# A change to a kernel

A Trainium2 kernel in Tile for eight cores. Each change is traced through the code before it is run; then its result is given, and at the end why.

## The inputs

From the reference program:

~~~python
kernel_name = 'mk_hybrid_d1_jaxref_r4_156df9'
~~~

The reference program's inputs, by name, type and shape, before any split over the cores:

~~~text
L0_attn_a_x: bfloat16 [2, 2048, 256]
L0_attn_a_Wq: bfloat16 [16, 256, 16]
L0_attn_a_Wk: bfloat16 [16, 256, 16]
L0_attn_a_Wv: bfloat16 [16, 256, 16]
L0_attn_b_in_proj_w: bfloat16 [8, 1024, 256]
L0_attn_b_conv_w: bfloat16 [8, 512, 1, 4]
L0_attn_b_conv_b: bfloat16 [8, 512]
L0_attn_b_out_proj_w: bfloat16 [8, 256, 512]
L0_attn_b_router_w1: bfloat16 [128, 256]
L0_attn_b_router_w2: bfloat16 [8, 128]
L0_ffn_weight: bfloat16 [256, 256]
~~~

## The kernel

This version passes the check below.

~~~python
from contextlib import ExitStack
import concourse.bass as bass
from concourse import mybir
from concourse.masks import make_identity
AF = mybir.ActivationFunctionType
OP = mybir.AluOpType
AX = mybir.AxisListType
F32 = mybir.dt.float32
BF = mybir.dt.bfloat16
I32 = mybir.dt.int32
ET = mybir.EngineType
EPS = 1e-5
S_SAFE = 75.0
RG = [list(range(8))]
NPRE = 16
ALL = ("core_a", "core_b", "hbm")
def input_shard_spec():
    return {
        "L0_attn_a_x": ("core_a", None, None),
        "L0_attn_a_Wq": (("core_b", "hbm"), None, None),
        "L0_attn_a_Wk": (("core_b", "hbm"), None, None),
        "L0_attn_a_Wv": (("core_b", "hbm"), None, None),
        "L0_attn_b_in_proj_w": (ALL, None, None),
        "L0_attn_b_out_proj_w": (ALL, None, None),
    }
def kernel(tc, ins, outs):
    nc = tc.nc
    x_d = ins["L0_attn_a_x"]
    out = outs[0]
    with ExitStack() as es:
        cst = es.enter_context(tc.sbuf_pool(name="cst", bufs=1))
        wk = es.enter_context(tc.sbuf_pool(name="wk", bufs=2))
        pS = es.enter_context(tc.psum_pool(name="pS", bufs=5))
        pO = es.enter_context(tc.psum_pool(name="pO", bufs=1))
        pW = es.enter_context(tc.psum_pool(name="pW", bufs=2))
        region = ExitStack()
        region.enter_context(tc.manual_schedule(engines={ET.PE, ET.Activation, ET.Pool, ET.DVE}))
        xs = cst.tile([128, 16, 256], BF, name="xs")
        xv = x_d[0].rearrange("(n p) d -> p n d", p=128)
        wqk = cst.tile([128, 2, 2, 4, 32], BF, name="wqk")
        nc.vector.memset(wqk[:], 0.0)
        wv = cst.tile([128, 4, 2, 16], BF, name="wv")
        zx = cst.tile([128, 16, 2, 4, 128], BF, name="zx")
        win_n = zx[:, 10:12].rearrange("p a b c t -> p (a b c t)").rearrange("p (o d) -> p o d", d=256)
        wout_n = zx[:, 12].rearrange("p b c t -> p (b c t)").rearrange("p (o d) -> p o d", d=512)
        wi_own = zx[:, 13:15].rearrange("p a b c t -> p (a b c t)")
        wo_own = zx[:, 15].rearrange("p b c t -> p (b c t)")
        wiall = cst.tile([128, 8, 2, 1024], BF, name="wiall")
        woall = cst.tile([128, 8, 4, 256], BF, name="woall")
        wf_n = cst.tile([128, 2, 256], BF, name="wf_n")
        w1_n = cst.tile([128, 256], BF, name="w1_n")
        cw_r = cst.tile([32, 512], BF, name="cw_r")
        cb_r = cst.tile([32, 128], BF, name="cb_r")
        w2_r = cst.tile([8, 128], BF, name="w2_r")
        xo = cst.tile([128, 4, 256], BF, name="xo")
        def load_qkv(eng, dst, nm):
            eng.dma_start(out=dst, in_=ins[nm].rearrange("h (k p) d -> p (h k) d", p=128))
        nc.sync.dma_start(out=xs[:, 0:2, :], in_=xv[:, 0:2, :])
        nc.scalar.dma_start(out=xs[:, 2:4, :], in_=xv[:, 2:4, :])
        nc.sync.dma_start(out=xs[:, 4:8, :], in_=xv[:, 4:8, :])
        for i, nm in enumerate(["L0_attn_a_Wq", "L0_attn_a_Wk"]):
            for k in range(2):
                nc.scalar.dma_start(out=wqk[:, i, k, :, 0:16], in_=ins[nm].rearrange("h (k p) d -> k p h d", p=128)[k])
        load_qkv(nc.scalar, wv[:].rearrange("p h k d -> p (h k) d"), "L0_attn_a_Wv")
        nc.sync.dma_start(out=xs[:, 8:12, :], in_=xv[:, 8:12, :])
        nc.sync.dma_start(out=xs[:, 12:16, :], in_=xv[:, 12:16, :])
        nc.sync.dma_start(out=win_n, in_=ins["L0_attn_b_in_proj_w"][0].rearrange("(o p) d -> p o d", p=128))
        nc.sync.dma_start(out=cw_r[:], in_=ins["L0_attn_b_conv_w"].rearrange("e (m p) o t -> (e m) (p o t)", p=128))
        nc.sync.dma_start(out=cb_r[:], in_=ins["L0_attn_b_conv_b"].rearrange("e (m p) -> (e m) p", p=128))
        nc.sync.dma_start(out=wout_n, in_=ins["L0_attn_b_out_proj_w"][0].rearrange("(o p) d -> p o d", p=128))
        nc.sync.dma_start(out=wf_n[:], in_=ins["L0_ffn_weight"].rearrange("(o p) d -> p o d", p=128))
        nc.sync.dma_start(out=w1_n[:], in_=ins["L0_attn_b_router_w1"][:, :])
        nc.sync.dma_start(out=w2_r[:], in_=ins["L0_attn_b_router_w2"][:, :])
        pid_s = nc.sync.partition_id()
        r_s = nc.sync.snap(pid_s % 4, min_val=0, max_val=3)
        for j in range(4):
            nc.sync.dma_start(out=xo[:, j, :], in_=x_d[0, bass.ds(r_s * 128 + 512 * j, 128), :])
        ident = cst.tile([128, 128], BF, name="ident")
        make_identity(nc, ident[:])
        identf = cst.tile([128, 128], F32, name="identf")
        nc.gpsimd.tensor_copy(identf[:], ident[:])
        mhalf = cst.tile([128, 4], F32, name="mhalf")
        nc.gpsimd.memset(mhalf[:], -0.5)
        vaug = cst.tile([128, 16, 4, 32], BF, name="vaug")
        nc.gpsimd.memset(vaug[:], 0.0)
        nc.gpsimd.memset(vaug[:, :, :, 16:17], 1.0)
        halo = cst.tile([128, 48 * 5], BF, name="halo")
        nc.gpsimd.memset(halo[:, 0:48], 0.0)
        onesm = cst.tile([128, 128], F32, name="onesm")
        nc.gpsimd.memset(onesm[:], 1.0)
        pid_g = nc.gpsimd.partition_id()
        hoff = nc.gpsimd.snap(pid_g * 6 + 18 + 24 * (((pid_g % 4) + 3) // 4), min_val=18, max_val=84)
        pid_v = nc.vector.partition_id()
        boff = nc.vector.snap((pid_v // 4) * 256, min_val=0, max_val=256)
        ones17 = cst.tile([128, 1], F32, name="ones17")
        nc.vector.tensor_reduce(ones17[:], ident[:].rearrange("p (h d) -> p h d", d=32)[:, :, 16], AX.X, OP.add)
        hselF = cst.tile([128, 4], F32, name="hselF")
        nc.vector.tensor_reduce(hselF[:], ident[:].rearrange("p (h d) -> p h d", d=32)[:, :, 0:16], AX.X, OP.add)
        hsel = cst.tile([128, 4], BF, name="hsel")
        nc.vector.tensor_copy(hsel[:], hselF[:])
        xhT = cst.tile([128, 2, 2048], BF, name="xhT")
        qT = cst.tile([128, 2048], BF, name="qT")
        kT = cst.tile([128, 2048], BF, name="kT")
        dg = [cst.tile([128, 4, 4, 128], BF, name=f"dg{e}") for e in range(8)]
        cwTb = cst.tile([128, 32, 4], BF, name="cwTb")
        cbT = cst.tile([128, 32], F32, name="cbT")
        tern = cst.tile([128, 2, 256], BF, name="tern")
        fscale = cst.tile([128, 1], F32, name="fscale")
        w1T = cst.tile([128, 2, 128], BF, name="w1T")
        w2T = cst.tile([128, 8], BF, name="w2T")
        hT = [cst.tile([128, 2, 131], BF, name=f"hT{j}") for j in range(4)]
        acc = [cst.tile([128, 256], F32, name=f"acc{j}") for j in range(4)]
        comb = [cst.tile([128, 8], F32, name=f"comb{j}") for j in range(4)]
        def wtile(shape, dt=F32, name="w"):
            return pW.tile(shape, dt, name=name, tag="w")
        def stile(shape, dt=F32, name="s"):
            return pS.tile(shape, dt, name=name, tag="s")
        def prep_conv():
            cwc = wk.tile([32, 4, 128], BF, name="cwc", bufs=1)
            nc.vector.tensor_copy(cwc[:], cw_r[:].rearrange("r (p t) -> r t p", t=4))
            yield
            pt = wtile([128, 1024], BF, "mt")
            for t in range(4):
                nc.tensor.transpose(pt[:, 32 * t:32 * t + 32], cwc[:, t, :], ident[0:32, 0:32])
            nc.tensor.transpose(pt[:, 128:160], cb_r[:], ident[0:32, 0:32])
            nc.vector.tensor_copy(cwTb[:].rearrange("p r t -> p t r"), pt[:, 0:128].rearrange("p (t r) -> p t r", t=4))
            nc.vector.tensor_copy(cbT[:], pt[:, 128:160])
        def prep_router():
            pt = wtile([128, 1024], BF, "rt")
            for k in range(2):
                nc.tensor.transpose(pt[:, 128 * k:128 * k + 128], w1_n[:, 128 * k:128 * k + 128], ident[:])
            nc.tensor.transpose(pt[:, 256:264], w2_r[:], ident[0:8, 0:8])
            nc.vector.tensor_copy(w1T[:].rearrange("p k o -> p (k o)"), pt[:, 0:256])
            nc.vector.tensor_copy(w2T[:], pt[:, 256:264])
        def prep_tern():
            wff = wf_n[:].rearrange("p k o -> p (k o)")
            asum = wk.tile([128, 1], F32, name="asum", bufs=1)
            nc.vector.tensor_reduce(asum[:], wff, AX.X, OP.add, apply_absolute_value=True)
            yield
            ps = wtile([128, 512], name="mf")
            nc.tensor.matmul(ps[:, 0:1], lhsT=onesm[:], rhs=asum[:], start=True, stop=True)
            yield
            nc.vector.tensor_scalar(fscale[:], ps[:, 0:1], 1.0 / 65536.0, EPS, OP.mult, OP.max)
            rs = wk.tile([128, 1], F32, name="rs", bufs=1)
            nc.vector.reciprocal(rs[:], fscale[:])
            wn = wk.tile([128, 512], BF, name="wn", bufs=1)
            nc.vector.tensor_scalar(wn[:], wff, rs[:, 0:1], -0.5, OP.mult, OP.is_lt)
            wp = wk.tile([128, 512], BF, name="wp", bufs=1)
            nc.vector.tensor_scalar(wp[:], wff, rs[:, 0:1], 0.5, OP.mult, OP.is_gt)
            nc.vector.tensor_tensor(wp[:], in0=wp[:], in1=wn[:], op=OP.subtract)
            yield 2
            pt = wtile([128, 1024], BF, "tt")
            for k in range(2):
                for o in range(2):
                    nc.tensor.transpose(pt[:, 256 * k + 128 * o:256 * k + 128 * o + 128], wp[:, 256 * o + 128 * k:256 * o + 128 * k + 128], ident[:])
            nc.vector.tensor_copy(tern[:].rearrange("p k o -> p (k o)"), pt[:, 0:512])
        def prep_diag(e, m):
            i0 = ident[:].unsqueeze(1).broadcast_to([128, 4, 128])
            i1 = cwTb[:, 4 * e + m, :].unsqueeze(2).broadcast_to([128, 4, 128])
            (nc.vector if m < 2 else nc.gpsimd).tensor_tensor(dg[e][:, m], in0=i0, in1=i1, op=OP.mult)
        def own_win(k):
            pt = wtile([128, 1024], BF, "wt")
            for o in range(8):
                nc.tensor.transpose(pt[:, 128 * o:128 * o + 128], win_n[:, o, 128 * k:128 * k + 128], ident[:])
            nc.vector.tensor_copy(wi_own[:, 1024 * k:1024 * k + 1024], pt[:])
        def own_wout():
            pt = wtile([128, 1024], BF, "wt")
            for m in range(4):
                for a in range(2):
                    nc.tensor.transpose(pt[:, 256 * m + 128 * a:256 * m + 128 * a + 128], wout_n[:, a, 128 * m:128 * m + 128], ident[:])
            nc.vector.tensor_copy(wo_own, pt[:])
        def gather(dst, src):
            with tc.collective(replica_groups=RG, shared_outs=[dst], sems=1) as cc:
                (recv,) = cc.sems
                cc.remote_dma_broadcast_einops(dst, src, remote_sem=recv, repeat="R p f -> S p R f")
                cc.wait_inc(recv, 16, acquire=[dst])
        def ln_stats(src):
            mv = wk.tile([128, 4, 2], F32, name="mv", bufs=4)
            st = wk.tile([128, 4, 6], F32, name="st", bufs=4)
            n = len(src)
            for i, s in enumerate(src):
                nc.vector.bn_stats(st[:, i, :], s)
            for i in range(n):
                nc.vector.bn_aggr(mv[:, i, :], st[:, i, :])
            rstd = wk.tile([128, 4], F32, name="rstd", bufs=4)
            nc.gpsimd.tensor_scalar(rstd[:, 0:n], mv[:, 0:n, 1], EPS, None, OP.add)
            nc.gpsimd.tensor_tensor(rstd[:, 0:n], in0=rstd[:, 0:n], in1=mhalf[:, 0:n], op=OP.pow)
            return mv, rstd
        def ln_apply(dst, src, stats, i=0):
            mv, rstd = stats
            nc.vector.tensor_scalar(dst, src, mv[:, i, 0:1], rstd[:, i:i + 1], OP.subtract, OP.mult)
        nq = pO.tile([128, 2, 4, 16], F32, name="nq", tag="o")
        pj = {}
        def p_stats(c):
            pj[c, "st"] = ln_stats([xs[:, 4 * c + i, :] for i in range(4)])
        def p_norm(c):
            xh = zx[:, 4 + c].rearrange("p b c t -> p (b c t)").rearrange("p (i d) -> p i d", d=256)
            for i in range(4):
                ln_apply(xh[:, i, :], xs[:, 4 * c + i, :], pj[c, "st"], i)
            pj[c, "xh"] = xh
        def p_tr(c):
            xh = pj[c, "xh"]
            pt = stile([128, 2, 512], BF, "xtp")
            for i in range(4):
                for k in range(2):
                    nc.tensor.transpose(pt[:, k, 128 * i:128 * i + 128], xh[:, i, 128 * k:128 * k + 128], ident[:])
            nc.scalar.copy(xhT[:, :, 512 * c:512 * c + 512], pt[:])
        def p_qkv(c):
            sl = slice(512 * c, 512 * c + 512)
            pp = []
            for i in range(2):
                ps = stile([128, 512], F32, "qkp")
                for k in range(2):
                    nc.tensor.matmul(ps[:], lhsT=wqk[:, i, k, :, :].rearrange("p h d -> p (h d)"), rhs=xhT[:, k, sl], start=(k == 0), stop=(k == 1))
                pp.append(ps)
            ps = stile([128, 512], F32, "vp")
            for i in range(4):
                for k in range(2):
                    nc.tensor.matmul(ps[:, 64 * i:64 * i + 64], lhsT=xhT[:, k, 512 * c + 128 * i:512 * c + 128 * i + 128], rhs=wv[:, :, k, :], start=(k == 0), stop=(k == 1))
            pj[c, "v"] = ps
            qs, ks = (zx[:, c, i].rearrange("p m t -> p (m t)") for i in range(2))
            pj[c, "sq"] = (qs, ks)
            if c < 3:
                nc.scalar.copy(qT[:, sl], pp[0][:])
                nc.scalar.activation(kT[:, sl], pp[1][:], AF.Identity, bias=ones17[:, 0:1])
                nc.gpsimd.tensor_tensor(qs, in0=qT[:, sl], in1=qT[:, sl], op=OP.mult)
                nc.gpsimd.tensor_tensor(ks, in0=kT[:, sl], in1=kT[:, sl], op=OP.mult)
            else:
                nc.scalar.activation(qs, pp[0][:], AF.Square)
                nc.vector.tensor_copy(qT[:, sl], pp[0][:])
                nc.scalar.activation(ks, pp[1][:], AF.Square)
                nc.scalar.activation(kT[:, sl], pp[1][:], AF.Identity, bias=ones17[:, 0:1])
        def p_dve(c):
            nc.vector.tensor_copy(vaug[:, 4 * c:4 * c + 4, :, 0:16], pj[c, "v"][:, 0:256].rearrange("p (i h d) -> p i h d", i=4, h=4))
        def p_nq(c):
            for i in range(2):
                for a in range(4):
                    nc.tensor.matmul(nq[:, i, :, 4 * c + a], lhsT=pj[c, "sq"][i][:, 128 * a:128 * a + 128], rhs=hsel[:], start=True, stop=True)
        def guard():
            mx = wk.tile([128, 8], F32, name="mx", bufs=1)
            nc.vector.tensor_reduce(mx[:], nq[:].rearrange("p a h n -> p (a h) n"), AX.X, OP.max)
            ps = wtile([128, 512], name="gp")
            for i in range(2):
                nc.tensor.matmul(ps[0:4, 128 * i:128 * i + 128], lhsT=mx[:, 4 * i:4 * i + 4], rhs=identf[:], start=True, stop=True)
            m2 = wk.tile([4, 2], F32, name="m2", bufs=1)
            nc.vector.tensor_reduce(m2[:], ps[0:4, 0:256].rearrange("p (a t) -> p a t", a=2), AX.X, OP.max)
            pr = wk.tile([4, 1], F32, name="pr", bufs=1)
            nc.vector.tensor_tensor(pr[:], in0=m2[:, 0:1], in1=m2[:, 1:2], op=OP.mult)
            nc.vector.tensor_scalar(pr[:], pr[:], 16.0 * S_SAFE * S_SAFE, None, OP.is_le)
            ps2 = wtile([128, 512], name="gp2")
            nc.tensor.matmul(ps2[0:1, 0:1], lhsT=pr[:], rhs=onesm[0:4, 0:1], start=True, stop=True)
            flag = cst.tile([1, 1], I32, name="flag")
            nc.vector.tensor_copy(flag[:], ps2[0:1, 0:1])
            return flag
        def true_max():
            mask = wk.tile([128, 128], F32, name="mask", bufs=1)
            nc.gpsimd.memset(mask[:], 0.0)
            nc.gpsimd.affine_select(out=mask[:], in_=mask[:], pattern=[[-1, 128]], compare_op=OP.is_ge, fill=-3.0e38, base=0, channel_multiplier=1)
            for qt in range(16):
                mm = wk.tile([128, 128], BF, name="mmx")
                nc.vector.memset(mm[:], 0.0)
                for h in range(4):
                    nk = (qt + 1) * 128
                    pm = wk.tile([128, 5], F32, name="pm")
                    np_ = 0
                    for k0 in range(0, nk, 512):
                        w = min(512, nk - k0)
                        ps = pS.tile([128, 512], F32, name="fs", tag="s")
                        nc.tensor.matmul(ps[:, 0:w], lhsT=qT[32 * h:32 * h + 16, 128 * qt:128 * qt + 128], rhs=kT[32 * h:32 * h + 16, k0:k0 + w], start=True, stop=True, tile_position=(32 * h, 0))
                        wf_ = w - 128 if k0 + w == nk else w
                        if wf_ > 0:
                            nc.vector.tensor_reduce(pm[:, np_:np_ + 1], ps[:, 0:wf_], AX.X, OP.max)
                            np_ += 1
                        if k0 + w == nk:
                            dd = wk.tile([128, 128], F32, name="dd")
                            nc.vector.tensor_tensor(dd[:], in0=ps[:, wf_:w], in1=mask[:], op=OP.add)
                            nc.vector.tensor_reduce(pm[:, np_:np_ + 1], dd[:], AX.X, OP.max)
                            np_ += 1
                    m1 = wk.tile([128, 1], F32, name="m1")
                    nc.vector.tensor_reduce(m1[:], pm[:, 0:np_], AX.X, OP.max)
                    nc.vector.tensor_scalar(mm[:, 32 * h + 16:32 * h + 17], m1[:], -1.0, None, OP.mult)
                ps = pS.tile([128, 512], F32, name="fm", tag="s")
                nc.tensor.matmul(ps[:, 0:128], lhsT=mm[:], rhs=ident[:], start=True, stop=True)
                sl = slice(128 * qt, 128 * qt + 128)
                nc.vector.tensor_tensor(qT[:, sl], in0=qT[:, sl], in1=ps[:, 0:128], op=OP.add)
        ot = {}
        ptile = {}
        last_exp = [None]
        def scores(j, kt):
            q0 = 512 * j
            c0 = max(0, kt * 128 - q0)
            w = 512 - c0
            ss = []
            for h in range(4):
                s = stile([128, 512])
                nc.tensor.matmul(s[:, 0:w], lhsT=kT[32 * h:32 * h + 17, 128 * kt:128 * kt + 128], rhs=qT[32 * h:32 * h + 17, q0 + c0:q0 + 512], start=True, stop=True, tile_position=(32 * h, 0))
                ss.append(s)
            for h in range(4):
                p = wk.tile([128, 512], BF, name="p", bufs=12)
                last_exp[0] = nc.scalar.activation(p[:, 0:w], ss[h][:, 0:w], AF.Exp, scale=0.25)
                if kt * 128 >= q0:
                    nc.gpsimd.affine_select(out=p[:, 0:128], in_=p[:, 0:128], pattern=[[1, 128]], compare_op=OP.is_ge, fill=0.0, base=0, channel_multiplier=-1)
                ptile[j, kt, h] = p
        def pv(j, kt):
            if kt == 0:
                ot[j] = pO.tile([128, 512], F32, name="ot", tag="o")
            c0 = max(0, kt * 128 - 512 * j)
            for h in range(4):
                p = ptile.pop((j, kt, h))
                nc.tensor.matmul(ot[j][32 * h:32 * h + 32, c0:512], lhsT=vaug[:, kt, h, :], rhs=p[:, 0:512 - c0], start=(kt == 0), stop=(kt == 4 * j + 3), tile_position=(0, 32 * h), skip_group_check=True)
        def transp(dst, src, ev=None):
            pt = wtile([128, 2, 128], BF, "tp")
            for k in range(2):
                nc.tensor.transpose(pt[:, k, :], src[:, 128 * k:128 * k + 128], ident[:])
            (ev or nc.vector.tensor_copy)(dst, pt[:])
        def ffn_mm(xnT, x1, dst):
            ps = wtile([128, 512], name="fp")
            for k in range(2):
                nc.tensor.matmul(ps[:, 0:256], lhsT=xnT[:, k, :], rhs=tern[:, k, :], start=(k == 0), stop=(k == 1))
            nc.vector.scalar_tensor_tensor(dst, in0=ps[:, 0:256], scalar=fscale[:, 0:1], in1=x1, op0=OP.mult, op1=OP.add)
        ready = set()
        def chain(j):
            oT = wk.tile([128, 512], BF, name="oT")
            nc.vector.tensor_copy(oT[:], ot[j][:])
            yield
            pt = wtile([128, 4, 4, 32], BF, "op")
            for qb in range(4):
                nc.tensor.transpose(pt[:, qb].rearrange("t h d -> t (h d)"), oT[:, 128 * qb:128 * qb + 128], ident[:])
            ov = pt[:].rearrange("t s h d -> t (s h) d")
            rd = wk.tile([128, 16], F32, name="rd")
            nc.vector.reciprocal(rd[:], ov[:, :, 16])
            snd = wk.tile([128, 8, 64], BF, name="snd")
            nc.vector.tensor_tensor(snd[:, 0:4, :].rearrange("t s (h d) -> t (s h) d", h=4), in0=ov[:, :, 0:16], in1=rd[:].unsqueeze(2).broadcast_to([128, 16, 16]), op=OP.mult)
            nc.vector.tensor_copy(snd[:, 4:8, :], snd[:, 0:4, :])
            yield
            ev = wk.tile([128, 8, 64], BF, name="ev")
            with tc.collective(replica_groups=RG, shared_outs=[ev[:]], sems=1) as cc:
                (recv,) = cc.sems
                cc.remote_dma_broadcast_einops(ev[:], snd[:], remote_sem=recv, rearrange="R p S f -> S p R f")
                cc.wait_inc(recv, 16, acquire=[ev[:]])
            yield 4
            x1 = wk.tile([128, 256], F32, name="x1")
            nc.vector.tensor_tensor(x1[:], in0=ev[:].rearrange("t r f -> t (r f)")[:, bass.ds(boff, 256)], in1=xo[:, j, :], op=OP.add)
            st = ln_stats([x1[:]])
            yield 3
            xn = wk.tile([128, 256], BF, name="xn", bufs=3)
            ln_apply(xn[:], x1[:], st)
            yield
            xnT = wk.tile([128, 2, 128], BF, name="xnT")
            transp(xnT[:], xn)
            yield
            ffn_mm(xnT, x1[:], acc[j][:])
            st = ln_stats([acc[j][:]])
            yield 3
            h = wk.tile([128, 256], BF, name="xn", bufs=3)
            ln_apply(h[:], acc[j][:], st)
            yield
            transp(hT[j][:, :, 3:131], h)
            hs = wk.tile([128, 6], BF, name="hs")
            nc.vector.tensor_copy(hs[:].rearrange("p (k t) -> p k t", k=2), hT[j][:, :, 128:131])
            yield
            hv = halo[:, 48 * (j + 1):48 * (j + 2)].rearrange("p (r f) -> p r f", r=8)
            gather(hv, hs[:])
            ps = wtile([128, 512], name="rp")
            for k in range(2):
                nc.tensor.matmul(ps[:, 0:128], lhsT=w1T[:, k, :], rhs=hT[j][:, k, 3:131], start=(k == 0), stop=(k == 1))
            rt = wk.tile([128, 128], BF, name="rt")
            nc.scalar.activation(rt[:], ps[:, 0:128], AF.Tanh, scale=0.5)
            yield 2
            rh = wk.tile([128, 128], BF, name="rh")
            nc.vector.scalar_tensor_tensor(rh[:], in0=rt[:], scalar=1.0, in1=ps[:, 0:128], op0=OP.add, op1=OP.mult)
            nc.gpsimd.tensor_copy(hT[j][:, :, 0:3], halo[:, bass.ds(hoff + 48 * j, 6)].rearrange("p (k t) -> p k t", k=2))
            ready.add(j)
            yield
            lp = wtile([128, 512], name="lp")
            nc.tensor.matmul(lp[:, 0:8], lhsT=rh[:], rhs=w2T[:], start=True, stop=True)
            lg = wk.tile([128, 8], F32, name="lg")
            nc.vector.tensor_copy(lg[:], lp[:, 0:8])
            m8 = wk.tile([128, 8], F32, name="m8")
            nc.vector.max(m8[:], lg[:])
            nb = wk.tile([128, 1], F32, name="nb")
            nc.vector.tensor_scalar(nb[:], m8[:, 0:1], m8[:, 1:2], -0.25, OP.add, OP.mult)
            yield 2
            tt = wk.tile([128, 8], F32, name="tt")
            nc.scalar.activation(tt[:], lg[:], AF.Tanh, bias=nb[:, 0:1], scale=0.5)
            yield 3
            t2 = wk.tile([128, 8], F32, name="t2")
            nc.vector.tensor_scalar(t2[:], tt[:], 1.0, 0.5, OP.add, OP.mult)
            nc.vector.scalar_tensor_tensor(comb[j][:], in0=lg[:], scalar=m8[:, 1:2], in1=t2[:], op0=OP.is_ge, op1=OP.mult)
        def zxu(j, e):
            return zx[:, 8 * j + e]
        def mm_z(ps, c0, j, e, m):
            for k in range(2):
                nc.tensor.matmul(ps[:, c0:c0 + 128], lhsT=wiall[:, e, k, 128 * m:128 * m + 128], rhs=hT[j][:, k, 3:131], start=(k == 0), stop=(k == 1))
        def mm_x(ps, c0, j, e, m):
            for k in range(2):
                nc.tensor.matmul(ps[:, c0:c0 + 131], lhsT=wiall[:, e, k, 512 + 128 * m:640 + 128 * m], rhs=hT[j][:, k, 0:131], start=(k == 0), stop=(k == 1))
        pxb = {}
        def pre_z(j, e):
            ps = wtile([128, 512], name="zp")
            for m in range(4):
                mm_z(ps, 128 * m, j, e, m)
            nc.vector.tensor_copy(zxu(j, e)[:, 0].rearrange("p m t -> p (m t)"), ps[:])
        def pre_x(j, e, mp):
            if mp == 0:
                pxb[j, e] = wk.tile([128, 4, 131], BF, name="pxb", bufs=2)
            xb = pxb[j, e]
            ps = wtile([128, 512], name="xp")
            for a in range(2):
                mm_x(ps, 131 * a, j, e, 2 * mp + a)
            nc.vector.tensor_copy(xb[:, 2 * mp:2 * mp + 2, :].rearrange("p a t -> p (a t)"), ps[:, 0:262])
        def pre_c(j, e):
            xb = pxb[j, e]
            ps = wtile([128, 512], name="cp")
            for m in range(4):
                for t in range(4):
                    nc.tensor.matmul(ps[:, 128 * m:128 * m + 128], lhsT=dg[e][:, m, t, :], rhs=xb[:, m, t:t + 128], start=(t == 0), stop=(t == 3))
            nc.vector.tensor_tensor(zxu(j, e)[:, 1], in0=ps[:].rearrange("p (m t) -> p m t", m=4), in1=cbT[:, 4 * e:4 * e + 4].unsqueeze(2).broadcast_to([128, 4, 128]), op=OP.add)
        def y_mm(j, e, g):
            ps = wtile([128, 512], name="yp")
            for m in range(4):
                nc.tensor.matmul(ps[:, 0:256], lhsT=g[m], rhs=woall[:, e, m, :], start=(m == 0), stop=(m == 3))
            nc.vector.scalar_tensor_tensor(acc[j][:], in0=ps[:, 0:256], scalar=comb[j][:, e:e + 1], in1=acc[j][:], op0=OP.mult, op1=OP.add)
        def fin_pre(j, e):
            zf = zxu(j, e).rearrange("p a m t -> p (a m t)")
            nc.scalar.activation(zf, zf, AF.Silu)
            z4 = zxu(j, e)
            nc.vector.tensor_tensor(z4[:, 0], in0=z4[:, 0], in1=z4[:, 1], op=OP.mult)
            return lambda: y_mm(j, e, [z4[:, 0, m, :] for m in range(4)])
        def d_x(j, e):
            xb = wk.tile([128, 4, 131], BF, name="xb", bufs=3)
            for mp in range(2):
                ps = stile([128, 512], name="dx")
                for a in range(2):
                    mm_x(ps, 131 * a, j, e, 2 * mp + a)
                (nc.vector.tensor_copy if mp == 0 else nc.scalar.copy)(xb[:, 2 * mp:2 * mp + 2, :].rearrange("p a t -> p (a t)"), ps[:, 0:262])
            zp = stile([128, 512], name="dz")
            for m in range(4):
                mm_z(zp, 128 * m, j, e, m)
            zs = wk.tile([128, 512], BF, name="zs", bufs=3)
            nc.scalar.activation(zs[:], zp[:], AF.Silu)
            return {"u": (j, e), "xb": xb, "zs": zs}
        def d_c(d):
            (j, e), xb, zs = d["u"], d["xb"], d["zs"]
            cs = wk.tile([128, 512], BF, name="cs", bufs=3)
            cp = stile([128, 512], name="dc")
            for m in range(4):
                for t in range(4):
                    nc.tensor.matmul(cp[:, 128 * m:128 * m + 128], lhsT=dg[e][:, m, t, :], rhs=xb[:, m, t:t + 128], start=(t == 0), stop=(t == 3))
            for m in range(4):
                nc.scalar.activation(cs[:, 128 * m:128 * m + 128], cp[:, 128 * m:128 * m + 128], AF.Silu, bias=cbT[:, 4 * e + m:4 * e + m + 1])
            nc.vector.tensor_tensor(cs[:], in0=zs[:], in1=cs[:], op=OP.mult)
            d["g"] = cs
        def d_y(d):
            j, e = d["u"]
            y_mm(j, e, [d["g"][:, 128 * m:128 * m + 128] for m in range(4)])
        def tail(js):
            n = len(js)
            st = ln_stats([acc[j][:] for j in js])
            yield
            xnT = wk.tile([128, 2, 2, 128], BF, name="xnT2", bufs=2)
            pt = wtile([128, 2, 2, 128], BF, "tp")
            for a, j in enumerate(js):
                xn = wk.tile([128, 256], BF, name="xn", bufs=3)
                ln_apply(xn[:], acc[j][:], st, a)
                for k in range(2):
                    nc.tensor.transpose(pt[:, a, k, :], xn[:, 128 * k:128 * k + 128], ident[:])
            nc.vector.tensor_copy(xnT[:, 0:n], pt[:, 0:n])
            yield
            ob = wk.tile([128, 2, 256], BF, name="ob")
            for a, j in enumerate(js):
                ffn_mm(xnT[:, a], acc[j][:], ob[:, a, :])
            yield
            eo = xs[:, 0:8 * n, :].rearrange("p (r a) f -> p r a f", r=8)
            gather(eo.rearrange("p r a f -> p r (a f)"), ob[:, 0:n, :].rearrange("p a f -> p (a f)"))
            for b in range(2):
                for a, j in enumerate(js):
                    (nc.sync if b == 0 else nc.scalar).dma_start(out=out[b, 512 * j:512 * j + 512, :].rearrange("(r t) d -> t r d", r=4), in_=eo[:, 4 * b:4 * b + 4, a, :])
        p_stats(0)
        p_stats(1)
        p_norm(0)
        p_tr(0)
        p_stats(2)
        p_norm(1)
        p_stats(3)
        p_norm(2)
        p_qkv(0)
        p_tr(1)
        p_norm(3)
        p_dve(0)
        p_qkv(1)
        p_tr(2)
        own_win(0)
        p_nq(0)
        p_qkv(2)
        p_tr(3)
        p_dve(1)
        own_win(1)
        gather(wiall[:].rearrange("p e k o -> p e (k o)"), wi_own)
        p_nq(1)
        p_dve(2)
        p_qkv(3)
        p_nq(2)
        p_dve(3)
        p_nq(3)
        flag = guard()
        cnt = nc.values_load(flag[:], min_val=0, max_val=4, engines=[ET.PE, ET.Activation, ET.DVE, ET.Pool])
        with tc.If(cnt < 4, preferred_fallthrough_block=False):
            true_max()
        steps = [(j, kt) for j in range(4) for kt in range(4 * j + 4)]
        n = len(steps)
        live = []
        def advance(i):
            for it in list(live):
                if it[1] <= i:
                    try:
                        it[1] = i + (next(it[0]) or 1)
                    except StopIteration:
                        live.remove(it)
        cand = ([(0, e) for e in range(8)] + [(1, e) for e in range(8)])[:NPRE]
        units = []
        open_c = []
        diags_v = [(e, m) for e in range(8) for m in range(2)]
        diags_p = [(e, m) for e in range(8) for m in range(2, 4)]
        live.append([prep_conv(), 0])
        live.append([prep_tern(), 2])
        scores(*steps[0])
        for i in range(n):
            j, kt = steps[i]
            advance(2 * i)
            new = cand and cand[0][0] in ready and i < n - 2 and not open_c
            if new:
                u = cand.pop(0)
                units.append(u)
                pre_z(*u)
            if i + 1 < n:
                scores(*steps[i + 1])
            if i >= 1:
                pv(*steps[i - 1])
                if steps[i - 1][1] == 4 * steps[i - 1][0] + 3:
                    live.append([chain(steps[i - 1][0]), 2 * i])
            advance(2 * i + 1)
            if new:
                pre_x(*u, 0)
                pre_x(*u, 1)
                open_c.append(u)
            elif open_c:
                pre_c(*open_c.pop(0))
            if i == 2:
                own_wout()
            if i == 3:
                prep_router()
            if i == 35:
                gather(woall[:].rearrange("p e m d -> p e (m d)"), wo_own)
            if i >= 2 and diags_v:
                prep_diag(*diags_v.pop(0))
            if kt < 4 * j and diags_p:
                prep_diag(*diags_p.pop(0))
                if j == 1:
                    prep_diag(*diags_p.pop(0))
        pv(*steps[n - 1])
        for d in diags_v + diags_p:
            prep_diag(*d)
        region.close()
        es.enter_context(tc.issue_after(last_exp[0].ins))
        live.append([chain(3), 0])
        direct = [(j, e) for j in range(4) for e in range(8) if (j, e) not in units]
        for u in open_c:
            pre_c(*u)
        pend, fin = [], list(units)
        left = {j: 8 for j in range(4)}
        t = 1000
        d1 = d2 = None
        def done(j):
            left[j] -= 1
            if left[j] == 0:
                if j >= 2:
                    live.append([tail([j]), 0])
                elif left[0] == 0 and left[1] == 0:
                    live.append([tail([0, 1]), 0])
        q = 0
        while q < len(direct) or d1 is not None or d2 is not None or fin or pend:
            d = None
            if q < len(direct) and (direct[q][0] in ready):
                d = d_x(*direct[q])
                q += 1
            advance(t)
            t += 1
            if pend:
                j, f = pend.pop(0)
                f()
                done(j)
            if d1 is not None:
                d_c(d1)
            if fin:
                u = fin.pop(0)
                pend.append((u[0], fin_pre(*u)))
            advance(t)
            t += 1
            if d2 is not None:
                d_y(d2)
                done(d2["u"][0])
            if len(fin) > 8 and pend and t > 1004:
                u = fin.pop(0)
                pend.append((u[0], fin_pre(*u)))
            while len(pend) > 1:
                j, f = pend.pop(0)
                f()
                done(j)
            d1, d2 = d, d1
        while live:
            advance(t)
            t += 1
~~~

## The check

Each version is built for the chip and then run in the instruction-level simulator with its race detector on. The run must end, and the outputs must be finite and agree with the reference within bounds. A version can fail by a data race, a semaphore race, a deadlock, NaN or inf, wrong values, a read of memory that it has not written, or a refusal by the build. The simulator fills memory that was never written with NaN and refuses most reads of bytes that still belong to an earlier tile. Tile gives a tile its slot at its first write; tiles of one tag take their slots in the order in which the code first writes them, while other ready work may be reordered; a deadlock over slots is found when the kernel is built.

## Change 1, to the kernel above

~~~diff
--- before.py
+++ after.py
@@ -30,7 +30,7 @@
     with ExitStack() as es:
         cst = es.enter_context(tc.sbuf_pool(name="cst", bufs=1))
         wk = es.enter_context(tc.sbuf_pool(name="wk", bufs=2))
-        pS = es.enter_context(tc.psum_pool(name="pS", bufs=5))
+        pS = es.enter_context(tc.psum_pool(name="pS", bufs=4))
         pO = es.enter_context(tc.psum_pool(name="pO", bufs=1))
         pW = es.enter_context(tc.psum_pool(name="pW", bufs=2))
         region = ExitStack()
@@ -113,20 +113,22 @@
         comb = [cst.tile([128, 8], F32, name=f"comb{j}") for j in range(4)]
         def wtile(shape, dt=F32, name="w"):
             return pW.tile(shape, dt, name=name, tag="w")
+        def ctile(shape, dt=F32, name="c"):
+            return pW.tile(shape, dt, name=name, tag="c", bufs=1)
         def stile(shape, dt=F32, name="s"):
             return pS.tile(shape, dt, name=name, tag="s")
         def prep_conv():
             cwc = wk.tile([32, 4, 128], BF, name="cwc", bufs=1)
             nc.vector.tensor_copy(cwc[:], cw_r[:].rearrange("r (p t) -> r t p", t=4))
             yield
-            pt = wtile([128, 1024], BF, "mt")
+            pt = ctile([128, 512], BF, "mt")
             for t in range(4):
                 nc.tensor.transpose(pt[:, 32 * t:32 * t + 32], cwc[:, t, :], ident[0:32, 0:32])
             nc.tensor.transpose(pt[:, 128:160], cb_r[:], ident[0:32, 0:32])
             nc.vector.tensor_copy(cwTb[:].rearrange("p r t -> p t r"), pt[:, 0:128].rearrange("p (t r) -> p t r", t=4))
             nc.vector.tensor_copy(cbT[:], pt[:, 128:160])
         def prep_router():
-            pt = wtile([128, 1024], BF, "rt")
+            pt = ctile([128, 512], BF, "rt")
             for k in range(2):
                 nc.tensor.transpose(pt[:, 128 * k:128 * k + 128], w1_n[:, 128 * k:128 * k + 128], ident[:])
             nc.tensor.transpose(pt[:, 256:264], w2_r[:], ident[0:8, 0:8])
@@ -137,7 +139,7 @@
             asum = wk.tile([128, 1], F32, name="asum", bufs=1)
             nc.vector.tensor_reduce(asum[:], wff, AX.X, OP.add, apply_absolute_value=True)
             yield
-            ps = wtile([128, 512], name="mf")
+            ps = ctile([128, 256], name="mf")
             nc.tensor.matmul(ps[:, 0:1], lhsT=onesm[:], rhs=asum[:], start=True, stop=True)
             yield
             nc.vector.tensor_scalar(fscale[:], ps[:, 0:1], 1.0 / 65536.0, EPS, OP.mult, OP.max)
@@ -149,7 +151,7 @@
             nc.vector.tensor_scalar(wp[:], wff, rs[:, 0:1], 0.5, OP.mult, OP.is_gt)
             nc.vector.tensor_tensor(wp[:], in0=wp[:], in1=wn[:], op=OP.subtract)
             yield 2
-            pt = wtile([128, 1024], BF, "tt")
+            pt = ctile([128, 512], BF, "tt")
             for k in range(2):
                 for o in range(2):
                     nc.tensor.transpose(pt[:, 256 * k + 128 * o:256 * k + 128 * o + 128], wp[:, 256 * o + 128 * k:256 * o + 128 * k + 128], ident[:])
@@ -239,7 +241,7 @@
         def guard():
             mx = wk.tile([128, 8], F32, name="mx", bufs=1)
             nc.vector.tensor_reduce(mx[:], nq[:].rearrange("p a h n -> p (a h) n"), AX.X, OP.max)
-            ps = wtile([128, 512], name="gp")
+            ps = ctile([128, 256], name="gp")
             for i in range(2):
                 nc.tensor.matmul(ps[0:4, 128 * i:128 * i + 128], lhsT=mx[:, 4 * i:4 * i + 4], rhs=identf[:], start=True, stop=True)
             m2 = wk.tile([4, 2], F32, name="m2", bufs=1)
@@ -247,7 +249,7 @@
             pr = wk.tile([4, 1], F32, name="pr", bufs=1)
             nc.vector.tensor_tensor(pr[:], in0=m2[:, 0:1], in1=m2[:, 1:2], op=OP.mult)
             nc.vector.tensor_scalar(pr[:], pr[:], 16.0 * S_SAFE * S_SAFE, None, OP.is_le)
-            ps2 = wtile([128, 512], name="gp2")
+            ps2 = ctile([128, 256], name="gp2")
             nc.tensor.matmul(ps2[0:1, 0:1], lhsT=pr[:], rhs=onesm[0:4, 0:1], start=True, stop=True)
             flag = cst.tile([1, 1], I32, name="flag")
             nc.vector.tensor_copy(flag[:], ps2[0:1, 0:1])
@@ -309,12 +311,12 @@
                 p = ptile.pop((j, kt, h))
                 nc.tensor.matmul(ot[j][32 * h:32 * h + 32, c0:512], lhsT=vaug[:, kt, h, :], rhs=p[:, 0:512 - c0], start=(kt == 0), stop=(kt == 4 * j + 3), tile_position=(0, 32 * h), skip_group_check=True)
         def transp(dst, src, ev=None):
-            pt = wtile([128, 2, 128], BF, "tp")
+            pt = ctile([128, 4, 128], BF, "tp")
             for k in range(2):
                 nc.tensor.transpose(pt[:, k, :], src[:, 128 * k:128 * k + 128], ident[:])
-            (ev or nc.vector.tensor_copy)(dst, pt[:])
+            (ev or nc.vector.tensor_copy)(dst, pt[:, 0:2, :])
         def ffn_mm(xnT, x1, dst):
-            ps = wtile([128, 512], name="fp")
+            ps = ctile([128, 256], name="fp")
             for k in range(2):
                 nc.tensor.matmul(ps[:, 0:256], lhsT=xnT[:, k, :], rhs=tern[:, k, :], start=(k == 0), stop=(k == 1))
             nc.vector.scalar_tensor_tensor(dst, in0=ps[:, 0:256], scalar=fscale[:, 0:1], in1=x1, op0=OP.mult, op1=OP.add)
@@ -323,7 +325,7 @@
             oT = wk.tile([128, 512], BF, name="oT")
             nc.vector.tensor_copy(oT[:], ot[j][:])
             yield
-            pt = wtile([128, 4, 4, 32], BF, "op")
+            pt = ctile([128, 4, 4, 32], BF, "op")
             for qb in range(4):
                 nc.tensor.transpose(pt[:, qb].rearrange("t h d -> t (h d)"), oT[:, 128 * qb:128 * qb + 128], ident[:])
             ov = pt[:].rearrange("t s h d -> t (s h) d")
@@ -361,7 +363,7 @@
             yield
             hv = halo[:, 48 * (j + 1):48 * (j + 2)].rearrange("p (r f) -> p r f", r=8)
             gather(hv, hs[:])
-            ps = wtile([128, 512], name="rp")
+            ps = ctile([128, 256], name="rp")
             for k in range(2):
                 nc.tensor.matmul(ps[:, 0:128], lhsT=w1T[:, k, :], rhs=hT[j][:, k, 3:131], start=(k == 0), stop=(k == 1))
             rt = wk.tile([128, 128], BF, name="rt")
@@ -372,7 +374,7 @@
             nc.gpsimd.tensor_copy(hT[j][:, :, 0:3], halo[:, bass.ds(hoff + 48 * j, 6)].rearrange("p (k t) -> p k t", k=2))
             ready.add(j)
             yield
-            lp = wtile([128, 512], name="lp")
+            lp = ctile([128, 256], name="lp")
             nc.tensor.matmul(lp[:, 0:8], lhsT=rh[:], rhs=w2T[:], start=True, stop=True)
             lg = wk.tile([128, 8], F32, name="lg")
             nc.vector.tensor_copy(lg[:], lp[:, 0:8])
@@ -459,7 +461,7 @@
             st = ln_stats([acc[j][:] for j in js])
             yield
             xnT = wk.tile([128, 2, 2, 128], BF, name="xnT2", bufs=2)
-            pt = wtile([128, 2, 2, 128], BF, "tp")
+            pt = ctile([128, 2, 2, 128], BF, "tp")
             for a, j in enumerate(js):
                 xn = wk.tile([128, 256], BF, name="xn", bufs=3)
                 ln_apply(xn[:], acc[j][:], st, a)
~~~

### Trace

1. The hunks, in order.
 - `pS` goes from `bufs=5` to `bufs=4` (tag "s").
 - A new helper `ctile` makes tiles in `pW` under tag "c" with `bufs=1`.
 - `prep_conv`'s `mt`, `prep_router`'s `rt`, and `prep_tern`'s `mf` and `tt` move from tag "w" to "c", as [128, 512] BF or [128, 256] F32.
 - `guard`'s `gp` and `gp2` move to "c".
 - `transp` moves to "c" with shape [128, 4, 128], and its copy reads `pt[:, 0:2, :]`.
 - `ffn_mm`'s `fp`, `chain`'s `op`, `rp` and `lp`, and `tail`'s `tp` move to "c".

2. PSUM banks. Before: pS 5 + pO 1 + pW 2 = 8. After: pS 4 + pO 1 + "w" 2 + "c" 1 = 8. Every "c" tile is 1024 bytes per partition (512 x 2 or 256 x 4), so each fits a 2 KiB bank. The Trainium skill gives 8 banks per partition, so space closes.

3. Shapes. `mt` uses columns 0..159, `rt` 0..263, `tt` 0..511 and `op` 4*4*32 = 512. `gp` uses 0..255 and `fp` 0..255. `rp` uses 0..127 and `lp` 0..7. `transp` writes indices 0 and 1 and copies exactly those. No index leaves its tile and no unwritten column is read.

4. Does tag "s" survive with four slots? `scores` writes four `s` tiles before the four Exp reads, which is exactly four. The next `scores` waits for earlier Exps, which stand earlier on the Activation queue. In the prologue, at `p_qkv(2)` the tile `vp` of c=1 is still held because `p_dve(1)` comes after `p_tr(3)`. Two `qkp` and one `vp` make 1 + 3 = 4. `p_tr(3)` then needs one slot back, which the Activation copies of `qkp` give, and those are issued before `p_tr(3)`'s own copy. Even if `vp` of c=2 had to wait for `p_dve(1)`, that DVE copy needs nothing later on PE than `own_win(0)`'s transposes and `vp` of c=1. There is no cycle.

5. Tag "c" has one slot, so the question is whether any "c" tile is still unread when the next one is first written. Closed within one segment: `mt`, `rt`, `tt`, `transp`, `fp`, `op` (last read is the `snd` multiply), `lp` and `tail`'s `tp`. In `guard`, `gp` is last read by the `m2` reduce before `gp2` is written. Two tiles stay open over a yield: `mf` in `prep_tern` and `rp` in `chain`.

6. `mf`. `prep_tern` is due at tick 2. Tick 2 does `asum`; tick 3 writes `mf`; tick 4 reads it in `nc.vector.tensor_scalar(fscale[:], ps[:, 0:1], ...)`. `prep_conv` wrote and read `mt` at tick 1. `prep_router()` runs at i = 3 after `advance(7)`, and `tt` runs at tick 6. Nothing else writes "c" between 3 and 4, so this one is harmless.

7. `rp`, first chain. The steps have j=0 at indices 0..3, j=1 at 4..11, j=2 at 12..23 and j=3 at 24..39. `chain(0)` is appended at i = 4 with due 8 and first runs in `advance(9)`. Its ticks, from the yields:
 - 9 `oT`; 10 `op` and `snd`; 11 the collective, `yield 4`;
 - 15 `x1`, `yield 3`; 18 `xn`; 19 `transp`; 20 `ffn_mm`, `yield 3`;
 - 23 `h`; 24 `transp` into `hT`; 25 `gather` and `rp`, `yield 2`;
 - 27 `rh`, which is the last read of `rp`; 28 `lp`.
 So `rp` holds the only "c" slot from tick 25 until the tick-27 DVE instruction.

8. Second chain. `steps[11]` is (1, 7), so at i = 12 `chain(1)` is appended with due 24, before `advance(25)`. In `advance(25)`, `chain(0)` writes `rp`, and then `chain(1)` does `oT` and becomes due at 26. In `advance(26)`, at the head of i = 13, `chain(0)` is not due (27) and `chain(1)` runs `pt = ctile([128, 4, 4, 32], BF, "op")` with its four transposes, then `nc.vector.reciprocal(rd[:], ov[:, :, 16])`. So `op` is first written, in code order, between the write of `rp` and its last read.

9. Can the machine get past that? This is inside `tc.manual_schedule(engines={ET.PE, ET.Activation, ET.Pool, ET.DVE})`, closed only by `region.close()` after the loop. The name and engine set indicate that these engines keep the written order; its definition is not printed. On PE the `op` transposes must wait for `rp`'s slot. The slot is freed only after `nc.vector.scalar_tensor_tensor(rh[:], ... in1=ps[:, 0:128] ...)` on DVE. On DVE that instruction stands behind `reciprocal(rd)` and the `snd` multiply, which read `op`. The Trainium skill states that VectorE's queue is strict FIFO. The cycle is therefore `op` transpose -> `rh` -> `reciprocal` -> `op` transpose.

10. Did the old version have the same overlap? Yes, but on tag "w" with two slots: `rp` in one and `op` in the other. No `pre_z` was yet drawing "w", because `ready.add(0)` happens at tick 27. The second slot made it legal, and the new tag removes it.

11. Remaining places. `chain(1)` writes `rp` at tick 25 + 16 = 41 and reads it at 43. `chain(2)` is appended at i = 24 and starts at 49, so that pair does not overlap. `chain(2)`'s `rp` falls at 65 to 67 with no other chain live. After the region, `chain(3)` and the tails share "c", where ready work may move, so a stop there is less sure. Bank conflicts: Tile gives live tiles separate banks and orders two engines' accesses to one tile's bank, and each row-tiled matmul (in `scores` and `true_max`) writes a tile of its own, so no race appears.

12. Weighing. Space, shapes and the four "s" slots hold. The single "c" slot is asked for by `op` of `chain(1)` while `rp` of `chain(0)` awaits a DVE read queued behind `op`'s own reader. With the written order kept, this is certain on every run and would be met when slots are assigned at build. The forecast is a deadlock.

Verdict before the run: it deadlocks (chance of passing: 4 in 100).

### Result

The version deadlocked.

~~~text
concourse.bass_interp.DeadlockException: Deadlock detected!
Tile op_1906 (needed by I-1907, InstMatmult from kernel.py::330) is waiting for a slot of tag 'c' of pool 'pW' (bufs=1); all of that tag's slots are held by rp_1897.
If the tiles on a line above must be live at the same time, raise bufs= for their tag or give some of them another tag.
Core 0, ins I-1908, InstMatmult from kernel.py::330 deadlocked waiting for instruction I-1907, InstMatmult from kernel.py::330 to start in instruction I-1908
Core 0, ins I-1909, InstMatmult from kernel.py::330 deadlocked waiting for instruction I-1908, InstMatmult from kernel.py::330 to start in instruction I-1909
Core 0, ins I-1912, InstReciprocal from kernel.py::333 deadlocked waiting for instruction I-1907, InstMatmult from kernel.py::330 to complete in instruction I-1912
Core 0, ins I-1912, InstReciprocal from kernel.py::333 deadlocked waiting for instruction I-1909, InstMatmult from kernel.py::330 to complete in instruction I-1912
Core 0, ins I-1912, InstReciprocal from kernel.py::333 deadlocked waiting for instruction I-1910, InstMatmult 
~~~

## Trying a fix

Steps 7 to 9 found this fault: op_1906 is the "op" tile of chain(1), rp_1897 the "rp" tile of chain(0), and I-1912 the reciprocal behind which the read of "rp" stands. "rp" spans a yield, so it needs a tag other than "c"; "mf" spans one safely.

~~~diff
--- before.py
+++ after.py
@@ -364,5 +364,5 @@
             hv = halo[:, 48 * (j + 1):48 * (j + 2)].rearrange("p (r f) -> p r f", r=8)
             gather(hv, hs[:])
-            ps = ctile([128, 256], name="rp")
+            ps = wtile([128, 512], name="rp")
             for k in range(2):
                 nc.tensor.matmul(ps[:, 0:128], lhsT=w1T[:, k, :], rhs=hT[j][:, k, 3:131], start=(k == 0), stop=(k == 1))
~~~

With "rp" on tag "w", every "c" tile except "mf" is read out in the segment that writes it, and nothing draws "c" between ticks 3 and 4. Tag "w" then holds one open "rp" and at most one closed tile, within its two slots. Banks stay 4 + 1 + 2 + 1 = 8. Four "s" slots cover the prologue peak in p_qkv(2). The remaining risk is a stop or race after the region that the first fault hid. Chance of passing: 92 in 100.

The patched version passed the check.

The pass confirms that moving `rp` off tag "c" removes the deadlock and that no second fault shows; the patched version was not run on a chip. It cures the fault, since `rp` and `op` no longer compete for one slot. It gives up one line of the change: `rp` uses tag "w" again. "so it needs a tag other than "c"" is too strong: reading `rp` before `yield 2` would also free its slot before `op`.

## Why change 1 failed

The rule that decides the case is the check's: a tile gets its slot at its first write, so a one-slot tag makes that write wait for the earlier tile's last read. The kept order, which the name `tc.manual_schedule` indicates, puts that read behind a reader of the waiting tile. Before the change, the two slots of tag "w" held both tiles.

The build stops while the instructions are being ordered, so no program exists and nothing reaches a chip.

The trace in hindsight. Steps 7 to 9 decided it, and their ticks hold on a recount. So do the 8 banks of step 2, the `mf` ticks 3 and 4 of step 6, and the later `rp` spans, 41 to 43 and 65 to 67, of step 11.

Step 9 rested on `tc.manual_schedule`, whose definition is not printed. The message settles the slot wait and the reciprocal behind it; the link through `rh` is read from the code. The part after `region.close()`, left less sure in step 11, was reached by the patched version, which passed with `op`, `lp`, `fp` and both kinds of `tp` still on the one slot of tag "c". The four "s" slots of step 4 were enough as well.

To carry over. When tiles move from a two-slot tag to a one-slot tag under a kept instruction order, list every tile that is still unread when other code may run, as across a yield. Check, tick by tick, whether anything first writes the same tag before that read. It is a deadlock where the read then stands, directly or through other instructions, behind something that needs the waiting tile.
